# A change to a kernel

A Trainium2 kernel in raw Bass. Each change is traced through the code before it is run; then its result is given, and at the end why.

## The inputs

From the reference program:

~~~python
kernel_name = 'mk_gnn_resnorm_d2_gnn_r32_8f750e'
~~~

The reference program's inputs, by name, type and shape:

~~~text
x: float32 [3125, 64]
src: int32 [103125]
dst: int32 [103125]
L0_gnn_Wl: float32 [3, 64, 64]
L0_gnn_Wr: float32 [3, 64, 64]
L0_gnn_b: float32 [3, 64]
L1_gnn_Wi: float32 [128, 64]
L1_gnn_bi: float32 [128]
L1_gnn_Wq: float32 [4, 128, 128]
L1_gnn_bq: float32 [4, 128]
L1_gnn_Wk: float32 [4, 128, 128]
L1_gnn_bk: float32 [4, 128]
L1_gnn_Wv: float32 [4, 128, 128]
L1_gnn_bv: float32 [4, 128]
L1_gnn_Ws: float32 [4, 128, 128]
L1_gnn_bs: float32 [4, 128]
L1_gnn_Wbeta: float32 [4, 1, 384]
L1_gnn_ln_g: float32 [4, 128]
L1_gnn_ln_b: float32 [4, 128]
L1_gnn_W1: float32 [4, 512, 128]
L1_gnn_b1: float32 [4, 512]
L1_gnn_W2: float32 [4, 128, 512]
L1_gnn_b2: float32 [4, 128]
L1_gnn_Wo: float32 [64, 128]
L1_gnn_bo: float32 [64]
~~~

## The kernel

This version passes the check below. Parts that the changes do not touch are left out, as marked.

~~~python
from contextlib import ExitStack
import concourse.bass as bass
from concourse import mybir
ALU = mybir.AluOpType
ACT = mybir.ActivationFunctionType
AX = mybir.AxisListType
F32 = mybir.dt.float32
BF16 = mybir.dt.bfloat16
I32 = mybir.dt.int32
P = 128
DEBUG = False
def build(nc, t_in, out, dbg=None):
    N, D = t_in["x"].shape
    E = t_in["src"].shape[0]
    HID = t_in["wqkvs"].shape[1]
    LS, LT = t_in["wlr"].shape[0], t_in["wqkvs"].shape[0]
    FF = t_in["w1t"].shape[2]
    HEADS = 8
    DH = HID // HEADS
    VW = DH + 1
    KV = HID + HEADS * VW
    FC = FF // P
    T = -(-N // P)
    NP = T * P
    LAST = N - (T - 1) * P
    DUMMY = NP
    CH = 8
    CH_LOG = 3
    NB = 4
# ... lines 30 to 35 left out
    ZW = 512
    Z_STORES = 16 * (3 + -(-((E + CH) // ZW) // P))
    G = next(g for g in (5, 4, 3, 2, 1) if T % g == 0)
    SS = 64
    SC = SS // CH
    LO = 32
    HI = NP // LO
# ... lines 43 to 46 left out
    with ctx:
        def sb(name, shape, dt=F32):
            return ctx.enter_context(nc.sbuf_tensor(name, shape, dt))
# ... lines 50 to 53 left out
        def dram(name, shape, dt=F32):
            return nc.dram_tensor(name, shape, dt, kind="Internal").ap()
# ... lines 56 to 63 left out
        ident = sb("ident", [P, P])
# ... lines 65 to 81 left out
        pool_a = sb("pool_a", [P, NB * CH * KV])
# ... lines 83 to 91 left out
        s_next = pool_a[0:64, 6 * P:6 * P + 64]
        s_before = pool_a[:, 7 * P:8 * P]
        s_col = pool_a[:, 8 * P:8 * P + 8]
        s_place = pool_a[:, 8 * P + 8:8 * P + 9].bitcast(I32)
        s_src = pool_a[:, 8 * P + 9:8 * P + 10].bitcast(I32)
        disorder = sb("disorder", [P, 2])
        hot_hi = [pool_a[:, JB * 32 * u:JB * 32 * (u + 1)].bitcast(BF16).rearrange("p (j c) -> p j c", c=64) for u in range(2)]
        hot_lo = [pool_a[:, JB * 32 * (2 + u):JB * 32 * (3 + u)].bitcast(BF16).rearrange("p (j c) -> p j c", c=64) for u in range(2)]
        keys_bc = pool_a[:, 0:NP]
        greater = pool_a[:, NP:2 * NP]
        deg_nat = sb("deg_nat", [64, 64])
# ... lines 103 to 109 stand in the diff
        rec = sb("rec", [P, T, 4], I32)
        run_at = sb("run_at", [P, 1])
        run_i = sb("run_i", [P, NB, 1], I32)
        raw = sb("raw", [P, NB, CH], I32)
# ... lines 114 to 118 left out
        xs = pool_a[:, 0:NB * CH * D].rearrange("p (u s d) -> p u s d", u=NB, s=CH)
        kv = pool_a[:, :].rearrange("p (u s d) -> p u s d", u=NB, s=CH)
        xp = pool_b[:, 0:T * D].rearrange("p (t d) -> p t d", d=D)
        kvn = pool_b[:, :].rearrange("p (t d) -> p t d", d=KV)
        x0 = sb("x0", [P, T, D])
        agg = sb("agg", [P, D])
        part = sb("part", [P, D])
        cat = sb("cat", [P, P])
        catT = sb("catT", [P, P])
        wlr = sb("wlr", [P, LS, D])
# ... lines 129 to 146 stand in the diff
        arena = sb("arena", [P, 3, T, HID])
        h_all = arena[:, 0, :, :]
        q_all = arena[:, 1, :, :]
        r_all = arena[:, 2, :, :]
        y_all = sb("y_all", [P, T, D])
        q_t = sb("q_t", [P, HID])
        prod = sb("prod", [P, CH, HID])
# ... lines 154 to 158 left out
        wv = sb("wv", [P, 2, CH + 1, HEADS * VW])
        acc = sb("acc", [P, G, HEADS * VW])
        rden = sb("rden", [P, G, HEADS])
        tri = sb("tri", [P, G, 3, HID])
        gate = sb("gate", [P, 4, G])
        y = sb("y", [P, G, HID])
        stats = sb("stats", [P, T, 6])
        mv = sb("mv", [P, T, 2])
        std = sb("std", [P, T])
        rstd = sb("rstd", [P, T])
        h1 = sb("h1", [P, G, HID])
        hs = sb("hs", [P, G, HID])
        turned_work = sb("turned_work", [P, 2 * G * P + 2 * FC * P])
# ... lines 172 to 178 stand in the diff
            return base[:, at:at + n // 2].bitcast(BF16)
        cw = P * LO // 2
        in_a = 3 * T * HID // cw
        where = [(free_a, i * cw) for i in range(in_a)] + [(pool_a, 5 * LO * D // 2 + i * cw) for i in range(NC - in_a)]
        cnt = [half(space, at, P * LO)[0:HI, :].rearrange("a (d b) -> a d b", b=LO) for space, at in where[:NC]]
        xnat = pool_a[0:HI, 0:LO * D].rearrange("a (b f) -> a b f", b=LO)
        x3 = half(pool_a, LO * D, LO * 3 * D)[0:HI, :].rearrange("a (b c f) -> a b c f", b=LO, c=3)
        slot_f = pool_a[:, 0:T * SS].rearrange("p (t s) -> p t s", s=SS)
        slot_v = pool_a[:, T * SS:2 * T * SS].rearrange("p (t s) -> p t s", s=SS)
        raw64 = pool_a[:, 2 * T * SS:3 * T * SS].bitcast(I32).rearrange("p (t s) -> p t s", s=SS)
        slot_i = pool_a[:, 3 * T * SS:4 * T * SS].bitcast(I32).rearrange("p (t s) -> p t s", s=SS)
# ... lines 190 to 206 left out
        p_turn = psum[0:2]
        p_wide = psum[2:4]
        p_f2 = psum[4:6]
        p_acc = psum[6]
        p_t2 = psum[7]
        names = """const_pool const_dve dst_free dst_ld src_ld zero_st hot_ready hot_used hist_done
# ... lines 213 to 215 left out
            out_ready out_st past_wait ones_ready b1_done b1_used w1_ld kv_ready kv_st d_ready e_done z_ready z_done var_ready std_done h1_ready h1_turned h1T_ready f1_done g_done f2_done hs_ready hs_turned hT_ready proj_done x1_ready x1_turned xT_ready hi_done hi_ready gelu_done fvar_ready fstd_done h_saved w_ready sum_done acc_saved o_done
# ... lines 217 to 219 left out
        S = {n: sem(n) for n in names}
# ... lines 221 to 226 left out
        def base(eng, t):
            return eng.value_load(meta[0:1, bass.ds(t, 1)], min_val=0, max_val=GMAX)
        def disordered(eng):
            return eng.value_load(meta[0:1, 30:31], min_val=0, max_val=E)
        def chunk_total(eng):
            return eng.value_load(meta[0:1, T:T + 1], min_val=NB, max_val=GMAX)
# ... lines 233 to 238 stand in the diff
            sp.dma_start(src_run[0:E].rearrange("(a b) -> a b", a=625),
                         t_in["src"].rearrange("(a b) -> a b", a=625)).then_inc(S["src_ld"], 16)
            sp.dma_start(xtab[0:N, :], t_in["x"]).then_inc(S["src_ld"], 16)
            sp.wait_ge(S["dst_free"], 1)
            sp.dma_start(dst_i[0:P - 1, :], t_in["dst"][0:(P - 1) * EJ].rearrange("(p j) -> p j", j=EJ)).then_inc(S["dst_ld"], 16)
            sp.dma_start(dst_i[P - 1:P, 0:EL], t_in["dst"][(P - 1) * EJ:E].rearrange("(p j) -> p j", p=1)).then_inc(S["dst_ld"], 16)
            sp.dma_start(dnext[0:P - 1, :], t_in["dst"][1:(P - 1) * EJ + 1].rearrange("(p j) -> p j", j=EJ)).then_inc(S["next_ld"], 16)
            sp.dma_start(dnext[P - 1:P, 0:EL - 1], t_in["dst"][(P - 1) * EJ + 1:E].rearrange("(p j) -> p j", p=1)).then_inc(S["next_ld"], 16)
            sp.dma_start(src_i[0:P - 1, :], t_in["src"][0:(P - 1) * EJ].rearrange("(p j) -> p j", j=EJ)).then_inc(S["src_i_ld"], 16)
            sp.dma_start(src_i[P - 1:P, 0:EL], t_in["src"][(P - 1) * EJ:E].rearrange("(p j) -> p j", p=1)).then_inc(S["src_i_ld"], 16)
# ... lines 249 to 251 left out
            rows = n_tail // ZW
            for r in range(0, rows, P):
                m = min(P, rows - r)
                sp.dma_start(src_run[E + r * ZW:E + (r + m) * ZW].rearrange("(p j) -> p j", j=ZW), zi[0:m, :]).then_inc(S["zero_st"], 16)
# ... lines 256 to 275 stand in the diff
            sp.wait_ge(S["nat_st"], 48)
            sp.dma_start(keys_bc, natural[0:1, 0:NP].partition_broadcast(P)).then_inc(S["nat_ldb"], 16)
            for i in range(3):
                sp.dma_start(nat_row[:, i, :], natural[i, 0:NP].rearrange("(t p) -> t p", p=P)).then_inc(S["nat_ld"], 16)
# ... lines 280 to 283 left out
            def feed(sems, layers, before=None):
                ids_ld, rows_ld, chunk_done, gathered = sems
                sp.sem_inc(chunk_done, NB)
                with sp.Fori(0, layers) as layer:
                    if before:
                        before(layer)
                    with sp.Fori(0, total, NB) as g:
                        q = layer * total + g
                        k = q // NB
                        for u in range(NB):
                            wait_count(sp, chunk_done, q + (u + 1))
                            sp.dma_start(ids[:, u, :], slot_ids[bass.ds(g + u, 1), :, :].rearrange("a p s -> (a p) s")).then_inc(ids_ld[u], 16)
                            if u >= 2:
                                wait_count(sp, rows_ld[u - 2], 16 * CH * k + 16 * CH)
                                sp.sem_inc(gathered, 1)
                            else:
                                with sp.If(g > 0):
                                    wait_count(sp, rows_ld[u + NB - 2], 16 * CH * k)
                                    sp.sem_inc(gathered, 1)
                    kl = (layer + 1) * total // NB
                    for u in range(NB - 2, NB):
                        wait_count(sp, rows_ld[u], 16 * CH * kl)
                        sp.sem_inc(gathered, 1)
            def lists_by_chunk():
                with sp.Fori(0, total, NB) as g:
                    k = g // NB
                    for u in range(NB):
                        wait_count(sp, raw_ld[u], 16 * k + 16)
                        sp.sem_inc(S["raw_in"], 1)
# ... lines 313 to 316 left out
                    sp.sem_inc(S["ids_stored"], NB)
# ... lines 318 to 331 left out
            def counts_in():
                with sp.Fori(0, LS) as layer:
# ... lines 334 to 336 left out
                    sp.dma_start(xnat.rearrange("a b f -> a (b f)"), xtab[0:NP, :].rearrange("(a b) f -> a (b f)", b=LO)).then_inc(S["xnat_ld"], 16)
# ... lines 338 to 344 left out
            with sp.If(base(sp, 1) > SC):
                lists_by_chunk()
                feed(SG, LS)
            with sp.Else():
                lists_and_counts()
# ... lines 350 to 356 stand in the diff
        @block.gpsimd
        def _(pool):
            nc.gpsimd.iota(diff_i[:, :], pattern=[[1, P]], base=0, channel_multiplier=-1).then_inc(S["const_pool"], 1)
            nc.gpsimd.iota(iota64_i[:, :], pattern=[[1, P]], base=0, channel_multiplier=0).then_inc(S["const_pool"], 1)
# ... lines 361 to 381 left out
            def gather(sems, layer, table, rows):
# ... lines 383 to 393 left out
            def store(table, rows, ready, stored, count):
                for t in range(T):
                    wait_count(pool, ready, count * T + (t + 1))
                    pool.indirect_dma_start(table, bass.IndirectOffsetOnAxis(ap=posn[:, t, 0:1], axis=0),
                                            rows[:, t, :], None).then_inc(stored, 16)
                wait_count(pool, stored, count * (16 * T) + 16 * T)
# ... lines 400 to 419 left out
            store(kvtab, kvn, S["kv_ready"], S["kv_st"], 0)
            with pool.Fori(0, LT - 1) as layer:
                gather(TR, layer, kvtab, kv)
                all_read(TR, layer)
# ... lines 424 to 430 stand in the diff
        @block.vector
        def _(dve):
            nc.vector.memset(dst_i, -1)
# ... lines 434 to 439 stand in the diff
            nc.vector.tensor_scalar(ident[:, :], diff_i[:, :], 0.0, None, ALU.is_equal)
            nc.vector.tensor_scalar(upper[:, :], diff_i[:, :], 0.0, None, ALU.is_gt)
            nc.vector.tensor_copy(iota64[:, :], iota64_i[:, :])
            nc.vector.tensor_copy(iota8[:, :], iota64_i[:, 0:CH])
# ... lines 444 to 449 left out
            nc.vector.tensor_reduce(disorder[:, 0:1], dhi, AX.X, ALU.add)
# ... lines 451 to 470 left out
            nc.vector.tensor_reduce(rowsum[:, 0:1], p_hist[0:64, 0:64], AX.X, ALU.add).then_inc(S["pre_ready"], 1)
# ... lines 472 to 480 left out
            nc.vector.tensor_tensor(off_nat[:, :], off_nat[:, :], deg_nat[:, :], ALU.subtract).then_inc(S["nat_ready"], 1)
# ... lines 482 to 520 left out
            def mask_by_chunk():
                with dve.Fori(0, T) as t:
                    dve.drain()
                    nc.vector.tensor_copy(left[:, :], deg_pos[:, bass.ds(t, 1)])
                    with dve.Fori(base(dve, t), base(dve, t + 1)) as g:
# ... lines 526 to 535 left out
                        nc.vector.tensor_scalar(ids_out[:, bass.ds(u, 1), :], rawf[:, :], float(DUMMY), None, ALU.add).then_inc(S["ids_ready"], 1)
# ... lines 537 to 542 left out
            def sage_by_gather():
                with dve.Fori(0, LS) as layer:
                    with dve.Fori(0, T) as t:
                        dve.drain()
                        nc.vector.memset(agg[:, :], 0.0)
                        with dve.Fori(base(dve, t), base(dve, t + 1)) as g:
                            wait_count(dve, SG[3], layer * total + g + 1)
                            dve.drain()
                            nc.vector.tensor_reduce(part[:, :], xs[:, bass.ds(g % NB, 1), :, :].rearrange("p u s d -> p d (u s)"),
                                                    AX.X, ALU.add).then_inc(SG[2], 1)
# ... lines 553 to 677 left out
            for t in range(T):
                nc.vector.tensor_scalar(x0[:, t, :], x0[:, t, :], mv[:, t, 0:1], rstd[:, t:t + 1], ALU.subtract, ALU.mult)
            dve.drain()
            nc.vector.memset(kvn[:, :, :], 1.0)
            nc.vector.memset(ones_row[:, :], 1.0)
            dve.drain().then_inc(S["ones_ready"], 1)
            dve.wait_ge(S["b1_done"], 1)
            nc.vector.tensor_copy(b1_all[:, :], p_t2[:, 0:LT * FC])
            dve.drain().then_inc(S["b1_used"], 1)
            with dve.Fori(0, T // G) as j:
                nc.vector.tensor_copy(y[:, :, 0:D], x0[:, bass.ds(j * G, G), :])
# ... lines 689 to 697 stand in the diff
                u = g % NB
                wait_count(dve, TR[3], ql + 1)
                dve.drain()
                nc.vector.tensor_tensor(prod[:, :, :], kv[:, bass.ds(u, 1), :, 0:HID].rearrange("p u s d -> p (u s) d"),
                                        q_t[:, :].unsqueeze(1).to_broadcast((P, CH, HID)), ALU.mult)
                nc.vector.tensor_scalar(empty[:, :], ids[:, bass.ds(u, 1), :], float(DUMMY), NEG, ALU.is_equal, ALU.mult)
                dve.drain()
                nc.vector.tensor_reduce(score[:, :, 0:CH].rearrange("p h s -> p s h"),
                                        prod[:, :, :].rearrange("p s (h d) -> p s h d", d=DH), AX.X, ALU.add)
# ... lines 707 to 712 left out
                nc.vector.tensor_tensor(delta[:, bass.ds(g % 2, 1), :, :].rearrange("p a h s -> p (a h) s"), score[:, :, :],
                                        top[:, :].unsqueeze(2).to_broadcast((P, HEADS, CH + 1)), ALU.subtract).then_inc(S["d_ready"], 1)
                dve.drain()
                nc.vector.tensor_copy(score[:, :, CH], top[:, :])
            def weigh(g, ql):
                u, v = g % NB, g % 2
                wait_count(dve, S["e_done"], ql + 1)
                nc.vector.tensor_tensor(wv[:, bass.ds(v, 1), 0:CH, :].rearrange("p a s (h w) -> p (a s) h w", w=VW),
                                        kv[:, bass.ds(u, 1), :, HID:KV].rearrange("p u s (h w) -> p (u s) h w", w=VW),
                                        expo[:, bass.ds(v, 1), :, 0:CH].rearrange("p a h s -> p (a s) h").unsqueeze(3).to_broadcast((P, CH, HEADS, VW)),
                                        ALU.mult).then_inc(TR[2], 1)
                wait_count(dve, S["sum_done"], ql + 1)
                nc.vector.tensor_tensor(wv[:, bass.ds(v, 1), CH, :].rearrange("p a (h w) -> p (a h) w", w=VW),
# ... lines 726 to 744 stand in the diff
                accw = acc[:, :, :].rearrange("p i (h w) -> p i h w", w=VW)
                nc.vector.tensor_scalar(rden[:, :, :], accw[:, :, :, DH], 1e-16, None, ALU.add)
                nc.vector.tensor_copy(tri[:, :, 1, :], r_all[:, ts, :])
                dve.drain()
                nc.vector.reciprocal(rden[:, :, :], rden[:, :, :])
                dve.drain()
                for i in range(G):
                    nc.vector.tensor_tensor(tri[:, i, 0, :].rearrange("p (h w) -> p h w", w=DH), accw[:, i, :, 0:DH],
                                            rden[:, i, :].unsqueeze(2).to_broadcast((P, HEADS, DH)), ALU.mult)
                dve.drain()
                nc.vector.tensor_tensor(tri[:, :, 2, :], tri[:, :, 0, :], tri[:, :, 1, :], ALU.subtract)
# ... lines 756 to 774 left out
                for i in range(G):
                    nc.vector.bn_aggr(mv[:, i, :], stats[:, i, :])
                dve.drain()
                nc.vector.tensor_scalar(std[:, 0:G], mv[:, 0:G, 1], 1e-5, None, ALU.add)
                dve.drain().then_inc(S["var_ready"], 1)
                wait_count(dve, S["std_done"], m + 2)
                nc.vector.reciprocal(rstd[:, 0:G], std[:, 0:G])
                dve.drain()
                for i in range(G):
                    nc.vector.tensor_scalar(y[:, i, :], y[:, i, :], mv[:, i, 0:1], rstd[:, i:i + 1], ALU.subtract, ALU.mult)
                dve.drain()
                nc.vector.tensor_tensor(y[:, :, :], y[:, :, :], lng_bc[:, bass.ds(layer, 1), :].to_broadcast((P, G, HID)), ALU.mult)
# ... lines 787 to 828 stand in the diff
            def run_starts():
                act.sem_inc(S["ids_stored"], NB)
                with act.Fori(0, T) as t:
                    act.drain()
                    nc.scalar.activation(run_at[:, :], off_pos[:, bass.ds(t, 1)], ACT.Copy)
                    with act.Fori(base(act, t), base(act, t + 1)) as g:
                        wait_count(act, S["ids_stored"], g + 1)
                        act.drain()
                        nc.scalar.activation(run_i[:, bass.ds(g % NB, 1), :], run_at[:, :], ACT.Copy).then_inc(S["run_ready"], 1)
                        nc.scalar.activation(run_at[:, :], run_at[:, :], ACT.Copy, bias=float(CH))
            def counts_out():
                for k in range(PAIRS):
                    act.wait_ge(S["halves_turned"], k + 1)
                    nc.scalar.copy(halvesT[:, k, :, :].rearrange("p c d -> p (c d)"), psum[k % 2][:, 0:2 * P]).then_inc(S["halvesT_ready"], 1)
                act.sem_inc(S["cq_ready"], 2)
# ... lines 844 to 854 left out
            def turned_cats():
                with act.Fori(0, LS * T) as n:
                    wait_count(act, S["catt"], n + 1)
                    nc.scalar.copy(catT[:, :], p_t[:, 0:P]).then_inc(S["catc"], 1)
            with act.If(base(act, 1) > SC):
                run_starts()
                turned_cats()
            with act.Else():
                counts_out()
                turned_cats()
# ... lines 865 to 894 stand in the diff
                act.drain()
                nc.scalar.copy(b1[:, :], b1_all[:, bass.ds(layer * FC, FC)])
                with act.Fori(0, T // G) as j:
                    m = layer * (T // G) + j
                    for i in range(G):
                        t = j * G + i
                        with act.Fori(base(act, t), base(act, t + 1)) as g:
                            wait_count(act, S["d_ready"], layer * total + g + 1)
                            v = bass.ds(g % 2, 1)
                            nc.scalar.activation(expo[:, v, :, :].rearrange("p a h s -> p (a h s)"),
                                                 delta[:, v, :, :].rearrange("p a h s -> p (a h s)"), ACT.Exp)
# ... lines 906 to 932 stand in the diff
            zb = zeros[:, 0:32].bitcast(BF16)
            pe.sem_inc(S["hot_used"], 2)
            nc.tensor.matmul(p_hist[0:64, 0:64], zb, zb, start=True, stop=False)
            with pe.Fori(0, EJ // (2 * JB)) as i:
                for u in range(2):
                    wait_count(pe, S["hot_ready"], 2 * i + (u + 1))
                    for j in range(JB):
                        mm = nc.tensor.matmul(p_hist[0:64, 0:64], hot_hi[u][:, j, :], hot_lo[u][:, j, :], start=False, stop=False)
                    mm.then_inc(S["hot_used"], 1)
# ... lines 942 to 945 left out
            for i in range(3):
                nc.tensor.transpose(p_t[:, i * T:(i + 1) * T], nat_row[:, i, :], ident[0:T, 0:T]).then_inc(S["nat_turned"], 1)
            pe.wait_ge(S["deg_ready"], 1)
            nc.tensor.transpose(p_t[0:T, 0:P], deg_pos[:, :], ident[:, :]).then_inc(S["degT_done"], 1)
# ... lines 950 to 953 left out
            pe.wait_ge(S["w_ld"], W_LOADS)
            def product(layer, n):
                wait_count(pe, S["catp"], n + 1)
                nc.tensor.transpose(p_t[:, 0:P], cat[:, :], ident[:, :]).then_inc(S["catt"], 1)
                wait_count(pe, S["catc"], n + 1)
                nc.tensor.matmul(p_y[:, 0:D], catT[:, :], wlr[:, bass.ds(layer, 1), :], start=True, stop=True).then_inc(S["mm_done"], 1)
            def count_edges():
# ... lines 961 to 967 left out
                pe.sem_inc(S["hot2_used"], 2)
                with pe.Fori(0, PAIRS) as k:
                    for v in range(4):
                        wait_count(pe, S["hot2_ready"], 4 * k + (v + 1))
                        wait_count(pe, S["cq_ready"], 4 * k + (v + 1))
                        for d in range(Q):
                            for c in range(2):
                                rows = slice(SS * c, SS * c + SS)
                                mm = nc.tensor.matmul(psum[4 * (v % 2) + 2 * c + d // 16][0:HI, d % 16 * LO:(d % 16 + 1) * LO],
                                                      hots[v % 2][0][rows, d, :], hots[v % 2][1][rows, d, :], start=True, stop=True)
                        mm.then_inc(S["hot2_used"], 1)
            def aggregate():
                pe.sem_inc(S["big_done"], NC)
                with pe.Fori(0, LS) as layer:
                    wait_count(pe, S["x3_ready"], layer + 1)
                    with pe.Fori(0, T // G) as j:
                        for i in range(G):
                            n = layer * T + j * G + i
                            wait_count(pe, cnt_ld[i], (layer * (T // G) + j) * 16 + 16)
                            for b in range(LO):
                                mm = nc.tensor.matmul(p_big[i % 2][:, 0:3 * D], cnt[i][:, :, b], x3[:, b, :, :].rearrange("a c f -> a (c f)"),
                                                      start=(b == 0), stop=(b == LO - 1))
                            mm.then_inc(S["big_done"], 1)
# ... lines 991 to 994 left out
            with pe.If(disordered(pe) > 0):
                with pe.Fori(0, EJ) as j:
                    wait_count(pe, S["s_hot"], j + 1)
                    nc.tensor.transpose(psum[1][0:64, 0:P], s_a[:, 0:64], ident[:, :])
                    nc.tensor.transpose(psum[1][0:64, P:2 * P], s_b[:, 0:64], ident[:, :]).then_inc(S["s_turned"], 1)
# ... lines 1000 to 1004 left out
            with pe.If(base(pe, 1) > SC):
# ... lines 1006 to 1008 left out
            with pe.Else():
                count_edges()
                aggregate()
# ... lines 1012 to 1053 stand in the diff
                            for s in range(CH + 1):
# ... lines 1055 to 1079 stand in the diff
    from concourse import mybir as mb
    from concourse.bass_utils import run_bass_kernel_spmd as run
    a = {k: np.asarray(v) for k, v in inputs.items()}
    turned = lambda w: np.swapaxes(w, -1, -2)
    given = {
        "x": a["x"], "src": a["src"], "dst": a["dst"],
        "wlr": np.concatenate([a["L0_gnn_Wl"], a["L0_gnn_Wr"]], axis=1),
        "bl": a["L0_gnn_b"],
        "wi": a["L1_gnn_Wi"].T, "bi": a["L1_gnn_bi"][None],
        "wqkvs": np.concatenate([turned(a["L1_gnn_W" + c]) for c in "qkvs"], axis=2),
# ... lines 1090 to 1097 left out
    arrays, t_in = {}, {}
    for name, v in given.items():
        v = np.ascontiguousarray(v)
        arrays["in_" + name] = v
        t_in[name] = nc.dram_tensor("in_" + name, v.shape, mb.dt.from_np(v.dtype), kind="ExternalInput").ap()
# ... lines 1103 to 1107 left out
~~~

## The check

Each version is built for the chip and then run in the instruction-level simulator with its race detector on. The run must end, and the outputs must be finite and agree with the reference within bounds. A version can fail by a data race, a semaphore race, a deadlock, NaN or inf, wrong values, a read of memory that it has not written, or a refusal by the build. The simulator fills memory that was never written with NaN and refuses most reads of bytes that still belong to an earlier tile.

## Change 1, to the kernel above

~~~diff
--- before.py
+++ after.py
@@ -103,7 +103,7 @@
         off_nat = sb("off_nat", [64, 64])
         key_nat = sb("key_nat", [64, 64])
         rowsum = sb("rowsum", [64, 2])
-        nat_row = sb("nat_row", [T, 3, P])
+        nat_row = pool_a[0:T, 2 * NP:2 * NP + 3 * P].rearrange("t (c p) -> t c p", c=3)
         nat_col = sb("nat_col", [P, 3, T])
         rank_f = sb("rank_f", [P, T])
         rank_i = sb("rank_i", [P, T], I32)
@@ -129,18 +129,16 @@
         bl_bc = sb("bl_bc", [P, LS, D])
         floors = sb("floors", [P, LS])
         wi = sb("wi", [D, HID])
-        wqkvs = sb("wqkvs", [P, LT, 4 * HID])
+        wqkvs = sb("wqkvs", [P, LT + 1, 4 * HID])
         w1 = sb("w1", [P, FF])
         w2 = sb("w2", [P, LT, FC, HID])
-        wo = sb("wo", [P, D])
         bi_bc = sb("bi_bc", [P, HID])
         ones_row = sb("ones_row", [1, P])
-        bqkvs_row = sb("bqkvs_row", [1, LT, 4 * HID])
+        bqkvs_row = sb("bqkvs_row", [1, LT + 1, 4 * HID])
         b2_row = sb("b2_row", [1, LT, HID])
         wbeta_bc = sb("wbeta_bc", [P, LT, 3 * HID])
         lng_bc = sb("lng_bc", [P, LT, HID])
         lnb_bc = sb("lnb_bc", [P, LT, HID])
-        bo_bc = sb("bo_bc", [P, D])
         b1_row = sb("b1_row", [LT * FC, P])
         b1_all = sb("b1_all", [P, LT * FC])
         b1 = sb("b1", [P, FC])
@@ -172,7 +170,7 @@
         h1T = turned_work[:, 0:G * P]
         hT = turned_work[:, G * P:2 * G * P]
         gT = turned_work[:, 2 * G * P:].rearrange("p (u c k) -> p u c k", u=2, c=FC)
-        triw = turned_work[:, 0:G * 3 * HID].rearrange("p (i f) -> p i f", i=G)
+        triw = wv[:, :, :, :].rearrange("p a s f -> p (a s f)")[:, 0:G * 3 * HID].rearrange("p (i f) -> p i f", i=G)
         NC = G
         free_a = arena[:, :, :, :].rearrange("p a t d -> p (a t d)")
         def half(base, at, n):
@@ -233,6 +231,8 @@
         def wait_count(eng, semaphore, count):
             eng.wait_ge(semaphore, count)
             eng.sem_inc(S["past_wait"], 1)
+        def column(i):
+            return p_f2[i % 2][:, i // 2 * P:(i // 2 + 1) * P]
         block = ctx.enter_context(nc.Block())
         @block.sync
         def _(sp):
@@ -256,20 +256,20 @@
             sp.dma_start(src_run[E + rows * ZW:2 * E + CH].rearrange("(p j) -> p j", p=1), zi[0:1, 0:n_tail - rows * ZW]).then_inc(S["zero_st"], 16)
             sp.dma_start(xtab[N:NP + 1, :], zeros[0:NP + 1 - N, 0:D]).then_inc(S["zero_st"], 16)
             sp.dma_start(kvtab[DUMMY:DUMMY + 1, :], zeros[0:1, 0:KV]).then_inc(S["zero_st"], 16)
-            for tile, name in ((wlr, "wlr"), (wqkvs, "wqkvs")):
-                sp.dma_start(tile[:, :, :], t_in[name].rearrange("l k n -> k l n")).then_inc(S["w_ld"], 16)
+            sp.dma_start(wlr[:, :, :], t_in["wlr"].rearrange("l k n -> k l n")).then_inc(S["w_ld"], 16)
+            sp.dma_start(wqkvs[:, 0:LT, :], t_in["wqkvs"].rearrange("l k n -> k l n")).then_inc(S["w_ld"], 16)
+            sp.dma_start(wqkvs[:, LT, 0:D], t_in["wo"]).then_inc(S["w_ld"], 16)
             for layer in range(LT):
                 sp.dma_start(w2[:, layer, :, :], t_in["w2t"][layer].rearrange("(c k) n -> k c n", k=P)).then_inc(S["w_ld"], 16)
-            for tile, name in ((wi, "wi"), (wo, "wo")):
-                sp.dma_start(tile[:, :], t_in[name]).then_inc(S["w_ld"], 16)
+            sp.dma_start(wi[:, :], t_in["wi"]).then_inc(S["w_ld"], 16)
             sp.dma_start(b1_row[:, :], t_in["b1"].rearrange("l (c k) -> (l c) k", k=P)).then_inc(S["w_ld"], 16)
             for tile, name in ((bl_bc, "bl"), (wbeta_bc, "wbeta"), (lng_bc, "lng"), (lnb_bc, "lnb")):
                 flat = t_in[name].rearrange("(a l) n -> a (l n)", a=1)
                 sp.dma_start(tile[:, :, :].rearrange("p l n -> p (l n)"), flat.partition_broadcast(P)).then_inc(S["w_ld"], 16)
-            for tile, name in ((bqkvs_row, "bqkvs"), (b2_row, "b2")):
-                sp.dma_start(tile[:, :, :], t_in[name].rearrange("(a l) n -> a l n", a=1)).then_inc(S["w_ld"], 16)
-            for tile, name in ((bi_bc, "bi"), (bo_bc, "bo")):
-                sp.dma_start(tile[:, :], t_in[name].partition_broadcast(P)).then_inc(S["w_ld"], 16)
+            for tile, name in ((bqkvs_row[:, 0:LT, :], "bqkvs"), (b2_row[:, :, :], "b2")):
+                sp.dma_start(tile, t_in[name].rearrange("(a l) n -> a l n", a=1)).then_inc(S["w_ld"], 16)
+            sp.dma_start(bqkvs_row[:, LT, 0:D], t_in["bo"]).then_inc(S["w_ld"], 16)
+            sp.dma_start(bi_bc[:, :], t_in["bi"].partition_broadcast(P)).then_inc(S["w_ld"], 16)
             sp.wait_ge(S["nat_ready"], 1)
             for i, t in enumerate((key_nat, off_nat, deg_nat)):
                 sp.dma_start(natural[i, :].rearrange("(a b) -> a b", b=64), t[:, :]).then_inc(S["nat_st"], 16)
@@ -350,7 +350,7 @@
                 counts_in()
             sp.sem_inc(S["f1_done"], 1)
             def load_w1(layer):
-                wait_count(sp, S["f1_done"], layer * T + 1)
+                wait_count(sp, S["f1_done"], layer * T + G + 1)
                 sp.dma_start(w1[:, :], t_in["w1t"][bass.ds(layer, 1), :, :].rearrange("a k n -> (a k) n")).then_inc(S["w1_ld"], 16)
             feed(TR, LT, load_w1)
             sp.wait_ge(S["out_st"], 16 * T)
@@ -424,7 +424,7 @@
                 store(kvtab, kvn, S["kv_ready"], S["kv_st"], layer + 1)
             gather(TR, LT - 1, kvtab, kv)
             for t in range(T):
-                pool.wait_ge(S["out_ready"], t // G + 1)
+                pool.wait_ge(S["out_ready"], t + 1)
                 m = P if t < T - 1 else LAST
                 pool.indirect_dma_start(out, bass.IndirectOffsetOnAxis(ap=posn[0:m, t, 0:1], axis=0),
                                         y_all[0:m, t, :], None).then_inc(S["out_st"], 16)
@@ -434,6 +434,8 @@
             nc.vector.memset(src_i, 0)
             nc.vector.memset(dnext, 1 << 20).then_inc(S["dst_free"], 1)
             nc.vector.memset(zeros[:, :], 0.0).then_inc(S["const_dve"], 1)
+            nc.vector.memset(wqkvs[:, LT, D:4 * HID], 0.0)
+            nc.vector.memset(bqkvs_row[:, LT, D:4 * HID], 0.0)
             nc.vector.memset(floors[:, 0:LS - 1], 0.0)
             nc.vector.memset(floors[:, LS - 1:LS], -3.0e38)
             dve.wait_ge(S["const_pool"], 4)
@@ -689,9 +691,9 @@
                 dve.drain().then_inc(S["x1_ready"], 1)
                 wait_count(dve, S["hi_done"], j * G + G)
                 for i in range(G):
-                    nc.vector.tensor_tensor(h1[:, i, :], p_f2[i // 4][:, i % 4 * P:(i % 4 + 1) * P], bi_bc[:, :], ALU.add)
+                    nc.vector.tensor_tensor(h1[:, i, :], column(i), bi_bc[:, :], ALU.add)
                 dve.drain().then_inc(S["hi_ready"], 1)
-                wait_count(dve, S["hs_ready"], j + 1)
+                wait_count(dve, S["hs_ready"], j * G + G)
                 nc.vector.tensor_copy(h_all[:, bass.ds(j * G, G), :], hs[:, :, :])
                 dve.drain().then_inc(S["h_saved"], 1)
             def scores(g, ql, layer):
@@ -726,19 +728,33 @@
                                         p_acc[:, 0:HEADS * VW].rearrange("p (h w) -> p h w", w=VW),
                                         expo[:, bass.ds(v, 1), :, CH:CH + 1].rearrange("p a h s -> p (a h) s").to_broadcast((P, HEADS, VW)),
                                         ALU.mult).then_inc(S["w_ready"], 1)
-            def attend(j, layer):
+            def attend(j, layer, m):
                 first = base(dve, j * G)
-                with dve.Fori(j * G, j * G + G) as t:
+                for i in range(G):
+                    t = j * G + i
                     dve.drain()
                     nc.vector.tensor_copy(q_t[:, :], q_all[:, bass.ds(t, 1), :])
                     nc.vector.memset(score[:, :, CH], 2 * NEG)
                     with dve.Fori(base(dve, t), base(dve, t + 1)) as g:
                         ql = layer * total + g
                         scores(g, ql, layer)
-                        with dve.If(g > first):
+                        if i:
                             weigh(g + (2 * NB - 1), ql - 1)
+                        else:
+                            with dve.If(g > first):
+                                weigh(g + (2 * NB - 1), ql - 1)
+                    if i:
+                        with dve.If(j > 0):
+                            new_state((j * G + (i - 1 - G)).with_bounds(min_val=0, max_val=T - 1), i - 1, m)
                 last = base(dve, j * G + G)
                 weigh(last + (2 * NB - 1), layer * total + last - 1)
+                with dve.If(j > 0):
+                    new_state((j * G - 1).with_bounds(min_val=0, max_val=T - 1), G - 1, m)
+            def new_state(t, i, m):
+                wait_count(dve, S["f2_done"], m * G + (i + 1))
+                nc.vector.tensor_tensor(hs[:, i, :], column(i), h1[:, i, :], ALU.add)
+                dve.drain().then_inc(S["hs_ready"], 1)
+                nc.vector.tensor_copy(h_all[:, bass.ds(t, 1), :], hs[:, i, :])
             def gate_and_norm(j, layer, m):
                 ts = bass.ds(j * G, G)
                 wait_count(dve, S["acc_saved"], m * G + (G + 1))
@@ -787,42 +803,38 @@
                 dve.drain()
                 nc.vector.tensor_tensor(h1[:, :, :], y[:, :, :], lnb_bc[:, bass.ds(layer, 1), :].to_broadcast((P, G, HID)), ALU.add)
                 dve.drain().then_inc(S["h1_ready"], 1)
-            def new_states(j, m):
+            def new_states(m):
                 wait_count(dve, S["f2_done"], m * G + G)
                 for i in range(G):
-                    nc.vector.tensor_tensor(hs[:, i, :], p_f2[i // 4][:, i % 4 * P:(i % 4 + 1) * P], h1[:, i, :], ALU.add)
-                dve.drain().then_inc(S["hs_ready"], 1)
-                nc.vector.tensor_copy(h_all[:, bass.ds(j * G, G), :], hs[:, :, :])
-                dve.drain().then_inc(S["h_saved"], 1)
-            def output(j):
-                wait_count(dve, S["o_done"], j * G + G)
-                for i in range(G):
-                    nc.vector.tensor_tensor(y[:, i, 0:D], p_f2[i // 4][:, i % 4 * P:i % 4 * P + D], bo_bc[:, :], ALU.add)
-                dve.drain()
-                nc.vector.tensor_tensor(y[:, :, 0:D], y[:, :, 0:D], x0[:, bass.ds(j * G, G), :], ALU.add)
-                dve.drain()
-                for i in range(G):
-                    nc.vector.bn_stats(stats[:, i, :], y[:, i, 0:D])
-                dve.drain()
-                for i in range(G):
-                    nc.vector.bn_aggr(mv[:, i, :], stats[:, i, :])
-                dve.drain()
-                nc.vector.tensor_scalar(std[:, 0:G], mv[:, 0:G, 1], 1e-5, None, ALU.add)
-                dve.drain().then_inc(S["fvar_ready"], 1)
-                wait_count(dve, S["fstd_done"], j + 1)
-                nc.vector.reciprocal(rstd[:, 0:G], std[:, 0:G])
-                dve.drain()
-                for i in range(G):
-                    nc.vector.tensor_scalar(y_all[:, bass.ds(j * G + i, 1), :], y[:, i, 0:D], mv[:, i, 0:1], rstd[:, i:i + 1], ALU.subtract, ALU.mult)
-                dve.drain().then_inc(S["out_ready"], 1)
+                    nc.vector.tensor_tensor(hs[:, i, :], column(i), h1[:, i, :], ALU.add).then_inc(S["hs_ready"], 1)
+                dve.drain()
+                nc.vector.tensor_copy(h_all[:, T - G:T, :], hs[:, :, :])
             with dve.Fori(0, LT) as layer:
                 with dve.Fori(0, T // G) as j:
                     m = layer * (T // G) + j
-                    attend(j, layer)
+                    attend(j, layer, m)
                     gate_and_norm(j, layer, m)
-                    new_states(j, m)
-                    with dve.If(layer == LT - 1):
-                        output(j)
+                new_states(layer * (T // G) + T // G)
+            wait_count(dve, S["kv_ready"], (LT + 1) * T)
+            dve.drain()
+            nc.vector.tensor_scalar(y_all[:, :, :], q_all[:, :, 0:D], float(DH) ** 0.5, None, ALU.mult)
+            dve.drain()
+            nc.vector.tensor_tensor(y_all[:, :, :], y_all[:, :, :], x0[:, :, :], ALU.add)
+            dve.drain()
+            for t in range(T):
+                nc.vector.bn_stats(stats[:, t, :], y_all[:, t, :])
+            dve.drain()
+            for t in range(T):
+                nc.vector.bn_aggr(mv[:, t, :], stats[:, t, :])
+            dve.drain()
+            nc.vector.tensor_scalar(std[:, :], mv[:, :, 1], 1e-5, None, ALU.add)
+            dve.drain().then_inc(S["fvar_ready"], 1)
+            dve.wait_ge(S["fstd_done"], 1)
+            nc.vector.reciprocal(rstd[:, :], std[:, :])
+            dve.drain()
+            for t in range(T):
+                nc.vector.tensor_scalar(y_all[:, t, :], y_all[:, t, :], mv[:, t, 0:1], rstd[:, t:t + 1],
+                                        ALU.subtract, ALU.mult).then_inc(S["out_ready"], 1)
         @block.scalar
         def _(act):
             act.wait_ge(S["meta_ready"], 1)
@@ -865,30 +877,38 @@
             act.wait_ge(S["var_ready"], 1)
             nc.scalar.activation(std[:, :], std[:, :], ACT.Sqrt)
             act.drain().then_inc(S["std_done"], 1)
-            def turned(src, dst, name_in, name_out, m):
-                for i in range(G):
-                    wait_count(act, S[name_in], m * G + (i + 1))
-                    nc.scalar.copy(dst[:, i * P:(i + 1) * P], src[i % 2][:, 0:P]).then_inc(S[name_out], 1)
-            def projections(j, n0):
-                for i in range(G):
-                    wait_count(act, S["proj_done"], n0 + (i + 1))
-                    ts = bass.ds(j * G + i, 1)
-                    p = p_wide[i % 2]
-                    nc.scalar.activation(q_all[:, ts, :], p[:, 0:HID], ACT.Copy, scale=float(DH) ** -0.5)
-                    nc.scalar.activation(kvn[:, ts, 0:HID], p[:, HID:2 * HID], ACT.Copy)
-                    nc.scalar.activation(kvn[:, ts, HID:KV].rearrange("p a (h w) -> p (a h) w", w=VW)[:, :, 0:DH],
-                                         p[:, 2 * HID:3 * HID].rearrange("p (h w) -> p h w", w=DH), ACT.Copy)
-                    nc.scalar.activation(r_all[:, ts, :], p[:, 3 * HID:4 * HID], ACT.Copy)
-                    act.drain().then_inc(S["kv_ready"], 1)
+            def turned(i, src, dst, name_in, name_out, m):
+                wait_count(act, S[name_in], m * G + (i + 1))
+                nc.scalar.copy(dst[:, i * P:(i + 1) * P], src[:, 0:P]).then_inc(S[name_out], 1)
+            def projections(i, t, m, bank):
+                wait_count(act, S["proj_done"], m * G + (i + 1))
+                ts = bass.ds(t, 1)
+                p = p_wide[bank]
+                nc.scalar.activation(q_all[:, ts, :], p[:, 0:HID], ACT.Copy, scale=float(DH) ** -0.5)
+                nc.scalar.activation(kvn[:, ts, 0:HID], p[:, HID:2 * HID], ACT.Copy)
+                nc.scalar.activation(kvn[:, ts, HID:KV].rearrange("p a (h w) -> p (a h) w", w=VW)[:, :, 0:DH],
+                                     p[:, 2 * HID:3 * HID].rearrange("p (h w) -> p h w", w=DH), ACT.Copy)
+                nc.scalar.activation(r_all[:, ts, :], p[:, 3 * HID:4 * HID], ACT.Copy)
+                act.drain().then_inc(S["kv_ready"], 1)
+            def gelus(i, m):
+                wait_count(act, S["f1_done"], m * G + (i + 2))
+                if i >= 2:
+                    wait_count(act, S["f2_done"], m * G + (i - 1))
+                for c in range(FC):
+                    nc.scalar.activation(gT[:, i % 2, c, :], p_wide[i % 2][:, c * P:(c + 1) * P], ACT.Gelu, bias=b1[:, c:c + 1])
+                act.drain().then_inc(S["g_done"], 1)
+            def state_on(i, t, m):
+                turned(i, p_turn[i % 2], hT, "hs_turned", "hT_ready", m)
+                projections(i, t, m, i % 2)
             with act.Fori(0, T // G) as j:
                 for i in range(G):
                     wait_count(act, S["x1_turned"], j * G + (i + 1))
                     nc.scalar.copy(h1T[0:D, i * P:(i + 1) * P], p_turn[i % 2][0:D, 0:P]).then_inc(S["xT_ready"], 1)
                 wait_count(act, S["hi_ready"], j + 1)
                 nc.scalar.activation(hs[:, :, :], h1[:, :, :], ACT.Gelu)
-                act.drain().then_inc(S["hs_ready"], 1)
-                turned(p_turn, hT, "hs_turned", "hT_ready", j)
-                projections(j, j * G)
+                act.drain().then_inc(S["hs_ready"], G)
+                for i in range(G):
+                    state_on(i, j * G + i, j)
             act.wait_ge(S["b1_used"], 1)
             total = chunk_total(act)
             with act.Fori(0, LT) as layer:
@@ -906,27 +926,29 @@
                             act.drain().then_inc(S["e_done"], 1)
                         wait_count(act, S["sum_done"], layer * total + base(act, t + 1) + 1)
                         nc.scalar.copy(acc[:, i, :], p_acc[:, 0:HEADS * VW]).then_inc(S["acc_saved"], 1)
+                        with act.If(j > 0):
+                            turned(i, p_turn[0], h1T, "h1_turned", "h1T_ready", m)
+                            gelus(i, m)
+                            if i:
+                                state_on(i - 1, (t - 1 - G).with_bounds(min_val=0, max_val=T - 1), m + (T // G - 1))
+                            if i == G - 1:
+                                state_on(i, (t - G).with_bounds(min_val=0, max_val=T - 1), m + (T // G - 1))
                     wait_count(act, S["z_ready"], m + 1)
                     nc.scalar.activation(gate[:, 1, :], gate[:, 0, :], ACT.Exp, scale=-1.0)
                     act.drain().then_inc(S["z_done"], 1)
                     wait_count(act, S["var_ready"], m + 2)
                     nc.scalar.activation(std[:, 0:G], std[:, 0:G], ACT.Sqrt)
                     act.drain().then_inc(S["std_done"], 1)
-                    turned(p_turn, h1T, "h1_turned", "h1T_ready", m)
-                    for i in range(G):
-                        wait_count(act, S["f1_done"], m * G + (i + 2))
-                        if i >= 2:
-                            wait_count(act, S["f2_done"], m * G + (i - 1))
-                        for c in range(FC):
-                            nc.scalar.activation(gT[:, i % 2, c, :], p_wide[i % 2][:, c * P:(c + 1) * P], ACT.Gelu, bias=b1[:, c:c + 1])
-                        act.drain().then_inc(S["g_done"], 1)
-                    turned(p_turn, hT, "hs_turned", "hT_ready", m + T // G)
-                    with act.If(layer < LT - 1):
-                        projections(j, m * G + T)
-                    with act.Else():
-                        wait_count(act, S["fvar_ready"], j + 1)
-                        nc.scalar.activation(std[:, 0:G], std[:, 0:G], ACT.Sqrt)
-                        act.drain().then_inc(S["fstd_done"], 1)
+                m = layer * (T // G) + (T // G - 1)
+                for i in range(G):
+                    turned(i, p_turn[i % 2], h1T, "h1_turned", "h1T_ready", m + 1)
+                for i in range(G):
+                    gelus(i, m + 1)
+                for i in range(G):
+                    state_on(i, T - G + i, m + T // G)
+            act.wait_ge(S["fvar_ready"], 1)
+            nc.scalar.activation(std[:, :], std[:, :], ACT.Sqrt)
+            act.drain().then_inc(S["fstd_done"], 1)
         @block.tensor
         def _(pe):
             pe.wait_ge(S["const_dve"], 2)
@@ -1012,42 +1034,54 @@
             nc.tensor.transpose(p_t2[:, 0:LT * FC], b1_row[:, :], ident[0:LT * FC, 0:LT * FC]).then_inc(S["b1_done"], 1)
             pe.wait_ge(S["ones_ready"], 1)
             pe.sem_inc(S["acc_saved"], 1)
+            for name in ("h1_turned", "h1T_ready", "f1_done", "g_done", "f2_done"):
+                pe.sem_inc(S[name], G)
             nc.tensor.matmul(p_acc[:, 0:HEADS * VW], ident[:, :], zeros[:, 0:HEADS * VW], start=True, stop=True).then_inc(S["sum_done"], 1)
-            def turn(states, name_in, name_out, copied, m, rows=P):
-                wait_count(pe, S[name_in], m + 1)
+            def turn(i, states, bank, name_in, count, name_out, rows=P):
+                wait_count(pe, S[name_in], count)
+                nc.tensor.transpose(p_turn[bank][0:rows, 0:P], states[:, i, 0:rows], ident[:, :]).then_inc(S[name_out], 1)
+            def project(i, layer, m, bank):
+                wait_count(pe, S["hT_ready"], m * G + (i + 1))
+                nc.tensor.matmul(p_wide[bank][:, :], ones_row[:, :], bqkvs_row[:, bass.ds(layer, 1), :], start=True, stop=False)
+                nc.tensor.matmul(p_wide[bank][:, :], hT[:, i * P:(i + 1) * P], wqkvs[:, bass.ds(layer, 1), :],
+                                 start=False, stop=True).then_inc(S["proj_done"], 1)
+            def project_all(layer, m):
                 for i in range(G):
                     if i >= 2:
-                        wait_count(pe, S[copied], m * G + (i - 1))
-                    nc.tensor.transpose(p_turn[i % 2][0:rows, 0:P], states[:, i, 0:rows], ident[:, :]).then_inc(S[name_out], 1)
-            def project(layer, m):
-                turn(hs, "hs_ready", "hs_turned", "hT_ready", m)
-                for i in range(G):
-                    wait_count(pe, S["hT_ready"], m * G + (i + 1))
+                        wait_count(pe, S["hT_ready"], m * G + (i - 1))
+                    turn(i, hs, i % 2, "hs_ready", m * G + (i + 1), "hs_turned")
+                for i in range(G):
                     if i >= 2:
                         wait_count(pe, S["kv_ready"], m * G + (i - 1))
-                    nc.tensor.matmul(p_wide[i % 2][:, :], ones_row[:, :], bqkvs_row[:, bass.ds(layer, 1), :], start=True, stop=False)
-                    nc.tensor.matmul(p_wide[i % 2][:, :], hT[:, i * P:(i + 1) * P], wqkvs[:, bass.ds(layer, 1), :],
-                                     start=False, stop=True).then_inc(S["proj_done"], 1)
-            def column(i, width):
-                return p_f2[i // 4][:, i % 4 * P:i % 4 * P + width]
-            with pe.Fori(0, T // G) as j:
-                turn(y, "x1_ready", "x1_turned", "xT_ready", j, rows=D)
-                for i in range(G):
-                    wait_count(pe, S["xT_ready"], j * G + (i + 1))
-                    nc.tensor.matmul(column(i, HID), h1T[0:D, i * P:(i + 1) * P], wi[:, :], start=True, stop=True).then_inc(S["hi_done"], 1)
-                project(0, j)
+                    project(i, layer, m, i % 2)
+            def inner(i, m):
+                wait_count(pe, S["h1T_ready"], m * G + (i + 1))
+                for c in range(FC):
+                    mm = nc.tensor.matmul(p_wide[i % 2][:, c * P:(c + 1) * P], w1[:, c * P:(c + 1) * P], h1T[:, i * P:(i + 1) * P],
+                                          start=True, stop=True)
+                mm.then_inc(S["f1_done"], 1)
             def outer(i, layer, m):
                 wait_count(pe, S["g_done"], m * G + (i + 1))
-                nc.tensor.matmul(column(i, HID), ones_row[:, :], b2_row[:, bass.ds(layer, 1), :], start=True, stop=False)
+                nc.tensor.matmul(column(i), ones_row[:, :], b2_row[:, bass.ds(layer, 1), :], start=True, stop=False)
                 for c in range(FC):
-                    mm = nc.tensor.matmul(column(i, HID), gT[:, i % 2, c, :], w2[:, bass.ds(layer, 1), c, :], start=False, stop=(c == FC - 1))
+                    mm = nc.tensor.matmul(column(i), gT[:, i % 2, c, :], w2[:, bass.ds(layer, 1), c, :], start=False, stop=(c == FC - 1))
                 mm.then_inc(S["f2_done"], 1)
+            with pe.Fori(0, T // G) as j:
+                for i in range(G):
+                    if i >= 2:
+                        wait_count(pe, S["xT_ready"], j * G + (i - 1))
+                    turn(i, y, i % 2, "x1_ready", j + 1, "x1_turned", rows=D)
+                for i in range(G):
+                    wait_count(pe, S["xT_ready"], j * G + (i + 1))
+                    nc.tensor.matmul(column(i), h1T[0:D, i * P:(i + 1) * P], wi[:, :], start=True, stop=True).then_inc(S["hi_done"], 1)
+                project_all(0, j)
             total = chunk_total(pe)
             with pe.Fori(0, LT) as layer:
                 wait_count(pe, S["w1_ld"], 16 * layer + 16)
                 with pe.Fori(0, T // G) as j:
                     m = layer * (T // G) + j
-                    with pe.Fori(j * G, j * G + G) as t:
+                    for i in range(G):
+                        t = j * G + i
                         wait_count(pe, S["acc_saved"], layer * T + t + 1)
                         with pe.Fori(base(pe, t), base(pe, t + 1)) as g:
                             wait_count(pe, S["w_ready"], layer * total + g + 1)
@@ -1055,25 +1089,30 @@
                                 mm = nc.tensor.matmul(p_acc[:, 0:HEADS * VW], ident[:, :], wv[:, bass.ds(g % 2, 1), s, :],
                                                       start=(s == 0), stop=(s == CH))
                             mm.then_inc(S["sum_done"], 1)
-                    turn(h1, "h1_ready", "h1_turned", "h1T_ready", m)
-                    for i in range(G):
-                        if i >= 2:
-                            wait_count(pe, S["g_done"], m * G + (i - 1))
-                        wait_count(pe, S["h1T_ready"], m * G + (i + 1))
-                        for c in range(FC):
-                            mm = nc.tensor.matmul(p_wide[i % 2][:, c * P:(c + 1) * P], w1[:, c * P:(c + 1) * P], h1T[:, i * P:(i + 1) * P],
-                                                  start=True, stop=True)
-                        mm.then_inc(S["f1_done"], 1)
-                        if i:
-                            outer(i - 1, layer, m)
-                    outer(G - 1, layer, m)
-                    with pe.If(layer < LT - 1):
-                        project((layer + 1).with_bounds(min_val=1, max_val=LT - 1), m + T // G)
-                    with pe.Else():
-                        turn(hs, "hs_ready", "hs_turned", "hT_ready", m + T // G)
-                        for i in range(G):
-                            wait_count(pe, S["hT_ready"], (m + T // G) * G + (i + 1))
-                            nc.tensor.matmul(column(i, D), hT[:, i * P:(i + 1) * P], wo[:, :], start=True, stop=True).then_inc(S["o_done"], 1)
+                        with pe.If(j > 0):
+                            nxt = m + (T // G - 1)
+                            turn(i, h1, 0, "h1_ready", m, "h1_turned")
+                            inner(i, m)
+                            outer(i, layer, m)
+                            if i:
+                                turn(i - 1, hs, (i - 1) % 2, "hs_ready", nxt * G + i, "hs_turned")
+                                project(i - 1, layer + 1, nxt, (i - 1) % 2)
+                            if i == G - 1:
+                                turn(i, hs, i % 2, "hs_ready", nxt * G + i + 1, "hs_turned")
+                                project(i, layer + 1, nxt, i % 2)
+                m = layer * (T // G) + (T // G - 1)
+                for i in range(G):
+                    if i >= 2:
+                        wait_count(pe, S["h1T_ready"], m * G + (G + i - 1))
+                    turn(i, h1, i % 2, "h1_ready", m + 1, "h1_turned")
+                for i in range(G):
+                    if i >= 2:
+                        wait_count(pe, S["g_done"], m * G + (G + i - 1))
+                    inner(i, m + 1)
+                    if i:
+                        outer(i - 1, layer, m + 1)
+                outer(G - 1, layer, m + 1)
+                project_all(layer + 1, m + T // G)
 def kernel(**inputs):
     import numpy as np
     import concourse.bacc as bacc
~~~

### Trace

1. Hunks in order.
- `nat_row` becomes a slice of `pool_a`, columns 2·NP to 2·NP+3P, on T partitions.
- `wqkvs` and `bqkvs_row` gain slot LT; `wo` and `bo_bc` go.
- `triw` moves from `turned_work` to `wv`.
- `column(i)` places column i in bank `p_f2[i % 2]`.
- SP: `wo` and `bo` load into slot LT, with `w_ld` still counted; `load_w1` waits for `layer * T + G + 1`.
- Pool: `out_ready` counts per tile.
- DVE: memsets of slot LT's tail; `hs_ready` counts per tile; `attend` unrolls over i and runs `new_state` for the previous group; `output` becomes a tail over all tiles.
- ACT: `turned`, `projections` and `gelus` are per i; `state_on(i)` is `turned` followed by `projections`.
- PE: G is added to five semaphores; `turn`, `project`, `inner` and `outer` are per i; `project_all` is new.

2. `nat_row`: does it overlap its neighbours in `pool_a`? `keys_bc` and `greater` end at 2·NP. `slot_i` ends at 4·T·SS = 256T = 2·NP. It starts exactly there. The `hot_*` tiles may reach further, but they feed `p_hist`, whose reduction leads to `nat_ready`, which SP awaits before the `natural` stores and the `nat_row` loads. Later users of those columns are partly left out, and nothing printed conflicts.

3. Loads: does `W_LOADS` still match? Before: 2 + LT + 2 + 1 + 4 + 2 + 2 = 13 + LT. After: `wlr`, `wqkvs`, `wo` (3) + LT + `wi` (1) + `b1` (1) + 4 + 2 + `bo` (1) + `bi` (1) = 13 + LT. The DVE memsets cover columns D to 4·HID, disjoint from the DMA into 0:D, and `ones_ready` follows them on DVE behind a drain before PE projects. Slot LT is therefore wholly written.

4. `triw`: with HID = 128, VW = 17 and G = 5, it needs 5·384 = 1920 columns; `wv` has 2·9·136 = 2448. `gate_and_norm` first waits for `acc_saved` at m·G + G + 1, which follows the last `sum_done`, so PE has finished reading `wv`. Closed.

5. The value of G matters below. `G = next(g for g in (5, 4, 3, 2, 1) if T % g == 0)`; `T = -(-N // P)` with N = 3125 and P = 128 gives T = 25. The old code put columns in `p_f2[i // 4]`, which uses its second bank only for G = 5. `where` also appends `pool_a` entries for `NC - in_a`, with NC = G and in_a = 384T // 2048, which matters only when G exceeds in_a. T = 20 gives in_a = 3 and T = 25 gives 4, both with G = 5. The code is laid out for G = 5, so that value is used.

6. First layer, j = 0, the code before the attention loop. ACT increments `hs_ready` by G = 5, so every `hs` wait of this group is met. PE then runs `project_all(0, 0)`, whose first loop is `if i >= 2: wait_count(pe, S["hT_ready"], m * G + (i - 1))` followed by `turn(i, hs, ...)`. Only after that whole loop comes the second, which calls `project(i, layer, m, i % 2)`.
- i = 0, 1: `turn` runs, and `hs_turned` reaches 2.
- i = 2: waits for `hT_ready` ≥ 1.
- i = 3: waits for `hT_ready` ≥ 2.
- i = 4: waits for `hT_ready` ≥ 3.

7. The partner is ACT: `for i in range(G): state_on(i, j * G + i, j)`. Inside, `turned(i, ...)` increments `hT_ready`, then `projections(i, ...)` starts with `wait_count(act, S["proj_done"], m * G + (i + 1))`.
- `state_on(0)`: `turned` sees `hs_turned` ≥ 1 and raises `hT_ready` to 1. `projections` waits for `proj_done` ≥ 1.
- `proj_done` is raised only by the second matmul of `project`.

8. Can PE reach `project(0)`? At i = 2 `hT_ready` is 1, so the third transpose issues. At i = 3 PE needs `hT_ready` = 2. That increment belongs to `turned(1)`, which is behind ACT's wait for `proj_done` ≥ 1. That in turn needs `project(0)`, which is behind PE's i = 3 wait. Each sequencer stands at its own wait, so the cycle is closed.

9. Does any spare increment break it? The new PE increments name `h1_turned`, `h1T_ready`, `f1_done`, `g_done` and `f2_done`; neither `hT_ready` nor `proj_done` is there. No other printed line increments either of those two. The old ACT code ran all G copies in `turned(p_turn, hT, ...)` before `projections`, which matched PE's all-turns-first order. The new ACT code interleaves them, while `project_all` does not. The cycle needs G ≥ 4; with G = 3 the loop would end at i = 2 and get through.

10. The pipelined part, on its own. Does `outer(i + 1)` overwrite the bank DVE reads for column i − 1? PE runs `turn(i - 1, hs, ...)` after `outer(i)`, awaiting `hs_ready`, which DVE raises after that read. Columns i and i − 1 lie in different banks. The Trainium skill's PSUM page makes simultaneous access by two engines to one bank and quadrant an error, and this order avoids it.

11. Does `inner(i + 1)` overwrite `p_wide` while ACT still reads projection i − 1? `inner(i + 1)` waits for `h1T_ready`, raised by ACT after `projections(i - 1)` and its drain. Closed. Inside the loop PE alternates one `turn` with one `project`, matching `state_on`, so no cycle arises there.

12. Offsets: block b's counts run to (b + 1)·G + i + 1 after the initial G, which equals m·G + i + 1 in slot m = b + 1, and (m + 1)·G + i + 1 after the loop. `f1_done` holds one more from SP, and `gelus` waits for i + 2. `nxt * G + i` is T + b·G + i for `hs_ready`. All agree. `project_all(layer + 1, ...)` after each layer would meet step 8's cycle again.

13. Weighing: the memory and bank orderings examined close. The certain fault is step 8, met in the first group before any attention layer: PE stands at `hT_ready` ≥ 2 and ACT at `proj_done` ≥ 1 on every schedule. G ≤ 3 would avoid it, but T = 25 gives G = 5. The forecast is a deadlock.

Verdict before the run: it deadlocks (chance of passing: 5 in 100).

### Result

The version deadlocked.

~~~text
DeadlockException: Deadlock detected!
simulate(): machine quiescent with 5 timeline(s) still parked — deadlock:
  Core 0: ACT waits for PE, PE waits for ACT.
  The program has branches, so an instruction said to be still to come may never run.
  Core 0: ACT is stuck at I-4456 (EventSemaphore, just before kernel.py:887): proj_done (Sem162) is 0 and must be >= 1. PE I-6347 (Matmult, kernel.py:1046) would add 1, but comes 8 instructions after I-6335, where PE is stuck; 14 more instructions would add to it.
  Core 0: PE is stuck at I-6335 (EventSemaphore, just before kernel.py:1042): hT_ready (Sem161) is 1 and must be >= 2. ACT I-4454 (TensorCopy, kernel.py:882) adds 1 on each pass of its loop, and ACT is stuck in that loop at I-4456; 14 more instructions would add to it.
  Core 0: DVE is stuck at I-3134 (EventSemaphore, just before kernel.py:694): hi_done (Sem166) is 5 and must be >= 10. PE I-6306 (Matmult, kernel.py:1076) adds 1 on each pass of its loop, and PE is stuck in that loop at I-6335; 4 more instructions would add to it.
  Core 0: PL is stuck at I-1592 (EventSemaphore, just before kernel.py:397): kv_ready (Sem145) is 0 and must be >= 1. ACT I-4487 (Drain, just before kernel.py:882) would add 1, but comes 9 instructions after I-4456, where ACT is stuck; 14 more instructions would add to it.
  Core 0: SP is stuck at I-585 (EventSemaphore, just after kernel.py:295): tran_rows_ld0 (Sem223) is 0 and must be >= 128. PL I-1742 (DMACopy, kernel.py:389) would add 16, but comes 84 instructions after I-1592, where PL is stuck; 15 more instructions would add to it.
~~~

## Trying a fix

Steps 6 to 8 found it: PE stands at `hT_ready` 1 of 2 in `project_all`, ACT at `proj_done` 0 of 1 in `projections`. PE must issue `project(i)` directly after `turn(i)`, matching `state_on`; this one helper serves the first groups and every layer's tail.

~~~diff
--- before.py
+++ after.py
@@ -1051,5 +1051,4 @@
                         wait_count(pe, S["hT_ready"], m * G + (i - 1))
                     turn(i, hs, i % 2, "hs_ready", m * G + (i + 1), "hs_turned")
-                for i in range(G):
                     if i >= 2:
                         wait_count(pe, S["kv_ready"], m * G + (i - 1))
~~~

Every `hT_ready` and `kv_ready` wait in the merged loop counts work ACT finishes before it needs the next transpose. `project(i - 1)` awaited the copy that frees `p_turn`, and `kv_ready` guards `p_wide`. Totals stay the same, and the attention loop already alternates this way. The main risk is a later fault that the early deadlock hid, such as a semaphore or memory race in the pipelined blocks or in reused `pool_a` columns; the printed orderings recounted close. Chance of passing: 83 in 100.

The patched version passed the check.

The run confirms that the cycle is gone; it was not run on a chip. The patch cures the fault and keeps the change. "PE must issue `project(i)` directly after `turn(i)`" is too strong: ACT copying all G tiles before `projections` would also break the cycle. Given up is a transpose of tile i + 1 ahead of `project(i)`. The merged loop's own `hT_ready` and `kv_ready` waits are now already implied. On PE's side `project_all` is the one place to mend.

## Why change 1 failed

The deciding rule comes from the code: each engine meets its own waits in program order, and these two depend on each other. Before the change ACT made all G copies before its first wait for a projection, which matched PE's two passes. A chip would hang too; the Trainium skill's page on debugging hangs lists an unsatisfiable set of semaphore waits as a usual cause.

The trace in hindsight. The forecast was right, and steps 6 to 8 decided it. Step 5 took G = 5; the message confirms it, since `hi_done` goes from 5 to a required 10 in the next group. Step 2 left later users of those `pool_a` columns open because lines are left out. The patched version passed with that hunk and the pipelining of steps 10 to 12 unchanged, so the simulator found no fault there. Step 12's remark that `project_all(layer + 1, ...)` would meet the cycle again was not run, as the first group stops first.

To carry over. When one engine's two passes over a group are merged into per-item steps, walk the partner engine's order with real counts: if a merged step waits for the partner's second pass, and the partner still finishes its whole first pass with waits inside it on the merged steps, the two deadlock once the group exceeds the look-ahead. Here that is three transposes: the wait at i = 2 is met by ACT's first copy, and the one at i = 3 is not, so G = 4 or more deadlocks.
